# A change to a kernel

A Trainium2 kernel in raw Bass. Each change is traced through the code before it is run; then its result is given, and at the end why.

## The inputs

From the reference program:

~~~python
kernel_name = 'mk_seq_preln_d4_jaxref_r8_61da82'
~~~

The reference program's inputs, by name, type and shape:

~~~text
L0_attn_x: float32 [4, 512, 128]
L0_attn_Wq: float32 [128, 128]
L0_attn_Wk: float32 [128, 128]
L0_attn_Wv: float32 [256, 128]
L0_attn_Wg: float32 [256, 128]
L0_attn_Wgk1: float32 [32, 128]
L0_attn_Wgk2: float32 [128, 32]
L0_attn_bgk2: float32 [128]
L0_attn_Wout: float32 [128, 256]
L0_attn_rms_w: float32 [64]
L0_ffn_w_gate: float32 [16, 128]
L0_ffn_w1_e: float32 [16, 64, 128]
L0_ffn_w3_e: float32 [16, 64, 128]
L0_ffn_w2_e: float32 [16, 128, 64]
L0_ffn_w1_s: float32 [128, 128]
L0_ffn_w3_s: float32 [128, 128]
L0_ffn_w2_s: float32 [128, 128]
L1_attn_q_a: float32 [16, 128, 64]
L1_attn_q_b: float32 [16, 64, 8]
L1_attn_k_a: float32 [16, 128, 64]
L1_attn_k_b: float32 [16, 64, 8]
L1_attn_v_w: float32 [128, 128]
L1_attn_v_b: float32 [128]
L1_attn_o_w: float32 [128, 128]
L1_attn_o_b: float32 [128]
L1_ffn_up: float32 [8, 256, 128]
L1_ffn_gate: float32 [8, 256, 128]
L1_ffn_down: float32 [8, 128, 256]
L1_ffn_router: float32 [8, 128]
L1_ffn_w_up_s: float32 [256, 128]
L1_ffn_w_gate_s: float32 [256, 128]
L1_ffn_w_down_s: float32 [128, 256]
L2_attn_ln1_g: float32 [128]
L2_attn_ln1_b: float32 [128]
L2_attn_ln2_g: float32 [128]
L2_attn_ln2_b: float32 [128]
L2_attn_ca_sub_w: float32 [2, 384, 128]
L2_attn_ca_Wl_w: float32 [1, 2]
L2_attn_ca_W_w: float32 [384, 128]
L2_attn_ca_B_w: float32 [384, 128]
L2_attn_ca_sub_b: float32 [2, 384]
L2_attn_ca_Wl_b: float32 [1, 2]
L2_attn_ca_W_b: float32 [384]
L2_attn_ca_B_b: float32 [384]
L2_attn_cp_sub_w: float32 [2, 128, 128]
L2_attn_cp_Wl_w: float32 [1, 2]
L2_attn_cp_W_w: float32 [128, 128]
L2_attn_cp_B_w: float32 [128, 128]
L2_attn_cp_sub_b: float32 [2, 128]
L2_attn_cp_Wl_b: float32 [1, 2]
L2_attn_cp_W_b: float32 [128]
L2_attn_cp_B_b: float32 [128]
L2_attn_cf_sub_w: float32 [2, 512, 128]
L2_attn_cf_Wl_w: float32 [1, 2]
L2_attn_cf_W_w: float32 [512, 128]
L2_attn_cf_B_w: float32 [512, 128]
L2_attn_cf_sub_b: float32 [2, 512]
L2_attn_cf_Wl_b: float32 [1, 2]
L2_attn_cf_W_b: float32 [512]
L2_attn_cf_B_b: float32 [512]
L2_attn_cm_sub_w: float32 [2, 128, 512]
L2_attn_cm_Wl_w: float32 [1, 2]
L2_attn_cm_W_w: float32 [128, 512]
L2_attn_cm_B_w: float32 [128, 512]
L2_attn_cm_sub_b: float32 [2, 128]
L2_attn_cm_Wl_b: float32 [1, 2]
L2_attn_cm_W_b: float32 [128]
L2_attn_cm_B_b: float32 [128]
L2_ffn_w1_w: float32 [512, 128]
L2_ffn_w1_s: float32 [512]
L2_ffn_w2_w: float32 [512, 128]
L2_ffn_w2_s: float32 [512]
L2_ffn_h1_w: float32 [512, 512]
L2_ffn_h1_s: float32 [512]
L2_ffn_h2_w: float32 [512, 512]
L2_ffn_h2_s: float32 [512]
L2_ffn_w3_w: float32 [128, 512]
L2_ffn_w3_s: float32 [128]
L3_attn_Wq: float32 [1024, 128]
L3_attn_bq: float32 [1024]
L3_attn_Wk: float32 [1024, 128]
L3_attn_bk: float32 [1024]
L3_attn_Wv: float32 [1024, 128]
L3_attn_bv: float32 [1024]
L3_attn_Wo: float32 [128, 1024]
L3_attn_bo: float32 [128]
L3_ffn_wg: float32 [128, 8]
L3_ffn_w1: float32 [8, 128, 512]
L3_ffn_b1: float32 [8, 512]
L3_ffn_w2: float32 [8, 512, 128]
L3_ffn_b2: float32 [8, 128]
~~~

## The kernel

This version passes the check below. Parts that the changes do not touch are left out, as marked.

~~~python
from contextlib import ExitStack
import concourse.bass as bass
from concourse import mybir
import numpy as np
STAGES = (0, 1, 2, 3, 4, 5, 6, 7)
ALU = mybir.AluOpType
ACT = mybir.ActivationFunctionType
AX = mybir.AxisListType
F32 = mybir.dt.float32
F32R = mybir.dt.float32r
BF16 = mybir.dt.bfloat16
U32 = mybir.dt.uint32
P = 128
B, S, D = 4, 512, 128
TPC = S // P
NT = B * TPC
T = B * S
# ... lines 18 to 27 left out
        self.eng, self.sem, self.base, self.total, self.n = eng, sem, base, total, 0
# ... lines 29 to 39 left out
class Shared:
    def __init__(self, nc, ctx, weights, extra):
        self.nc, self.weights, self.extra = nc, weights, extra
        self.x = ctx.enter_context(nc.sbuf_tensor("x_resid", [P, NT, D], F32))
        self.xnT = ctx.enter_context(nc.sbuf_tensor("xnT", [P, T], F32))
        self.ident = ctx.enter_context(nc.sbuf_tensor("ident", [P, P], F32))
        self.identb = ctx.enter_context(nc.sbuf_tensor("identb", [P, P], BF16))
        self.mhalf = ctx.enter_context(nc.sbuf_tensor("mhalf", [P, NT], F32))
# ... lines 48 to 56 left out
    def sem(self, name):
        s = self.sems.enter_context(self.nc.semaphore(name))
        self.fresh.append(s)
        return s
# ... lines 61 to 71 left out
    def spare(self, ctx, name, stage, n):
# ... lines 73 to 78 left out
        return ctx.enter_context(self.nc.sbuf_tensor(name, [P, n], F32))[:, :]
# ... lines 80 to 96 left out
class LayerNorm:
    def __init__(self, sh, ctx, tag, ps=None, src=None, keep=None, affine=None, split=False):
# ... lines 99 to 103 left out
        self.sh, self.ps, self.keep, self.affine = sh, ps, keep, affine
        self.src = sh.x if src is None else src
        sb = lambda n, shape: ctx.enter_context(nc.sbuf_tensor(f"{tag}_{n}", shape, F32))
        sem = lambda n: sh.sem(f"{tag}_{n}")
        self.stats = sb("ln_stats", [P, NT, 6])
        self.mv = sb("ln_mv", [P, NT, 2])
        self.rstd = sb("ln_rstd", [P, NT])
# ... lines 111 to 116 left out
    def vector(self, dve):
        nc = self.sh.nc
        for t in range(NT):
# ... lines 120 to 123 left out
        dve.wait_ge(self.s_stats, NT)
        nc.vector.bn_aggr(self.mv[:, NT - 1, :], self.stats[:, NT - 1, :]).then_inc(self.s_mv, 1)
        for t in range(NT):
# ... lines 127 to 150 left out
    def low_part_by(self, maker, eng, c):
# ... lines 152 to 154 left out
        maker.tensor_tensor(self.lo[:, cs], self.sh.xnT[:, cs], self.hi[:, cs].bitcast(F32),
# ... lines 156 to 168 left out
    def turned(self, pe, c, ps=None):
# ... lines 170 to 173 left out
        for i in range(TPC):
            pe.wait_ge(self.s_xn, c * TPC + i + 1)
            last = self.sh.nc.tensor.transpose(ps[:, i * P:(i + 1) * P], self.xn_tile(c, i),
                                               self.sh.ident[:, :])
        last.then_inc(self.s_T, 1)
    def copied(self, act, c, ps=None):
        nc = self.sh.nc
        act.wait_ge(self.s_T, c + 1)
        dst, ps = self.sh.xnT[:, c * S:(c + 1) * S], self.ps[c % 2][:, :] if ps is None else ps
# ... lines 183 to 210 left out
    def scalar(self, which=None):
# ... lines 212 to 218 left out
def ranks(nc, st, rank, s, before, gt, eq, parts=(0, 1, 2)):
# ... lines 220 to 242 left out
def gated_linear_attention(sh, stage, heads=4, dk=32, dv=64, rank=32, gate_norm=32.0, rms_eps=1e-5):
# ... lines 244 to 249 left out
    with ExitStack() as ctx:
        sb = lambda m, shape, dt=F32: ctx.enter_context(nc.sbuf_tensor(f"{tag}_{m}", shape, dt))
        sem = lambda m: sh.sem(f"{tag}_{m}")
        bank = lambda m, n=1: ctx.enter_context(nc.psum_tensor(f"{tag}_{m}", [P, n, S], F32))
# ... lines 254 to 269 left out
        it, ij = sb("iota_t", [P, W], mybir.dt.int32), sb("iota_j", [P, W], mybir.dt.int32)
# ... lines 271 to 407 left out
        def _(pe):
# ... lines 409 to 415 left out
            def project(c):
                pe.wait_ge(ln.ready, c + 1)
                xc = sh.xnT[:, cols(c)]
# ... lines 419 to 437 left out
            def values(c):
                for i in range(TPC):
                    ps = take("vg", c, i)
                    at = c * S + i * P
                    nc.tensor.matmul(ps, sh.xnT[:, at:at + P], w["wvg"], start=True, stop=True).then_inc(s_vg, 1)
# ... lines 443 to 480 left out
            def to_end(c):
                ps = take("kd", c)
                pe.wait_ge(s_zkq, (c + 1) * NF)
                for i in range(TPC):
                    last = nc.tensor.transpose(ps[:, i * P:(i + 1) * P], zkq[:, LAST, i * P:(i + 1) * P], sh.ident[:, :])
# ... lines 486 to 518 left out
            def turn_o(c):
                pe.wait_ge(s_og, c + 1)
                for i in range(TPC):
                    for k in range(2):
                        last = nc.tensor.transpose(ps_o[:, k, i * P:(i + 1) * P], og[:, i, k * P:(k + 1) * P], sh.ident[:, :])
# ... lines 524 to 533 left out
            def turn_half(k):
                pe.wait_ge(s_og, B + k)
                for i in range(TPC)[two(k)]:
                    for n in range(2):
                        last = nc.tensor.transpose(ps_a[:, n, i * P:(i + 1) * P], og[:, i, n * P:(n + 1) * P], sh.ident[:, :])
# ... lines 539 to 920 left out
def route_groups(nc, st, part, s, comb, before, gt, eq, small, groups=4, top_groups=2, top=4):
# ... lines 922 to 958 left out
def routed_ffn(sh, stage, n_exp, f_exp, f_shared, score_func, route, part_steps):
# ... lines 960 to 966 left out
    with ExitStack() as ctx:
        sb = lambda n, shape, dt=F32: ctx.enter_context(nc.sbuf_tensor(f"{tag}_{n}", shape, dt))
        sem = lambda n: sh.sem(f"{tag}_{n}")
        bank = lambda n, shape=(P, S), dt=F32: ctx.enter_context(nc.psum_tensor(f"{tag}_{n}", list(shape), dt))
# ... lines 971 to 991 left out
        scores = sb("scores", [P, NT, n_exp])
# ... lines 993 to 995 left out
        before = sb("before", [P, n_exp, n_exp], BF16)
# ... lines 997 to 1039 left out
        def _(pe):
            pe.wait_ge(sh.wsem[stage], 16)
            def logits(first, n):
                pe.wait_ge(ln.ready, first + n)
                out = ps_logits(first, n)
                for t in range(n * TPC):
                    at = (first * TPC + t) * P
                    last = nc.tensor.matmul(out[:, t, :], sh.xnT[:, at:at + P], w["router"], start=True, stop=True)
# ... lines 1048 to 1096 left out
            def turn_y(c):
                pe.wait_ge(s_yT, c + 1)
                pe.wait_ge(s_combT, min(c + 2, B))
                for i in range(TPC):
                    last = nc.tensor.transpose(ps_route[:, i * P:(i + 1) * P], yT[:, i * P:(i + 1) * P],
                                               sh.ident[:, :])
# ... lines 1103 to 1122 left out
        def _(act):
# ... lines 1124 to 1133 left out
            nc.scalar.activation(scores[:, TPC:NT, :], ps_logits(1, B - 1), score_func).then_inc(s_scores, 1)
# ... lines 1135 to 1216 left out
def ternary_ffn(sh, stage, hid=512):
    nc, w, tag = sh.nc, sh.w(stage), f"s{stage}"
    n = hid // P
    with ExitStack() as ctx:
        sb = lambda m, shape, dt=F32: ctx.enter_context(nc.sbuf_tensor(f"{tag}_{m}", shape, dt))
        sem = lambda m: sh.sem(f"{tag}_{m}")
        bank = lambda m, shape=(P, S): ctx.enter_context(nc.psum_tensor(f"{tag}_{m}", list(shape), F32))
        ps_a = [bank(f"a{i}") for i in range(2)]
        ps_b = [bank(f"b{i}") for i in range(2)]
        ps_y = [bank(f"y{i}", (P, TPC, D)) for i in range(2)]
# ... lines 1227 to 1278 left out
        def _(pe):
            pe.sem_inc(s_p1, 1)
            pe.sem_inc(s_y, 1)
# ... lines 1282 to 1284 left out
            for c in range(B):
# ... lines 1286 to 1322 left out
                for k in range(n):
                    pe.wait_ge(s_h2, c * n + k + 1)
                    for i in range(TPC):
                        last = nc.tensor.matmul(ps_y[0][:, i, :], h2[:, k, i * P:(i + 1) * P], w3s[:, k, :],
# ... lines 1327 to 1353 left out
        def _(dve):
            dve.sem_inc(s_h0, 1)
            dve.sem_inc(s_x, 1)
# ... lines 1357 to 1366 left out
            for c in range(B):
# ... lines 1368 to 1386 left out
                nc.vector.tensor_tensor(sh.x[:, tiles(c), :], sh.x[:, tiles(c), :], ps_y[0][:, :, :],
# ... lines 1388 to 1431 left out
def causal_attention(sh, stage, ctx, ln, probs, p1, p2, po, pm, wst, qk_bias, s_wst, wv, wo, v_bias, o_bias, scale,
# ... lines 1433 to 1436 left out
    sem = lambda m: sh.sem(f"{tag}_{m}")
# ... lines 1438 to 1475 left out
    def _(pool):
# ... lines 1477 to 1489 left out
        pool.wait_ge(ln.s_xn, NT)
# ... lines 1491 to 1517 left out
    def _(pe):
# ... lines 1519 to 1535 left out
        def values(item):
            c = item[1]
            odd_bank(item)
            for i in range(TPC):
                last = nc.tensor.matmul(pm[:, i * P:(i + 1) * P], sh.xnT[:, c * S + i * P:c * S + (i + 1) * P], wv,
# ... lines 1541 to 1553 left out
        def max_transposes(item):
# ... lines 1555 to 1557 left out
            for i in range(TPC):
                last = nc.tensor.transpose(pm[:, i * P:(i + 1) * P],
                                           wide[:, q % 2, i, :, :].rearrange("p x r -> p (x r)"), sh.ident[:, :])
# ... lines 1561 to 1587 left out
        def turn(q):
            pe.wait_ge(s_oq, q + 1)
            for i in range(TPC):
                last = nc.tensor.transpose(po[:, i * P:(i + 1) * P], oq[:, i * P:(i + 1) * P], sh.ident[:, :])
            last.then_inc(s_turn, 1)
        def turn_out(item):
            odd_bank(item)
            pe.wait_ge(s_norm, QUADS * (item[1] + 1))
            for i in range(TPC):
                last = nc.tensor.transpose(pm[:, i * P:(i + 1) * P], o[:, i, :], sh.ident[:, :])
# ... lines 1598 to 1735 left out
def low_rank_attention(sh, stage):
    nc, w, tag = sh.nc, sh.w(stage), f"s{stage}"
    R = 64
    with ExitStack() as ctx:
        bank = lambda m, shape=(P, S): ctx.enter_context(nc.psum_tensor(f"{tag}_{m}", list(shape), F32))
# ... lines 1741 to 1785 left out
def generated_attention(sh, stage):
    nc, w, tag = sh.nc, sh.w(stage), f"s{stage}"
    width = sum(n for _, n in L2_SEGMENTS)
    with ExitStack() as ctx:
        bank = lambda m, shape=(P, S): ctx.enter_context(nc.psum_tensor(f"{tag}_{m}", list(shape), F32))
        sem = lambda m: sh.sem(f"{tag}_{m}")
# ... lines 1792 to 1809 left out
        def params_vector(dve):
            outer.vector(dve)
            dve.wait_ge(outer.s_xn, NT)
# ... lines 1813 to 1856 left out
def generated_mlp(sh, stage, hid=512):
# ... lines 1858 to 1860 left out
    with ExitStack() as ctx:
        sb = lambda m, shape, dt=F32: ctx.enter_context(nc.sbuf_tensor(f"{tag}_{m}", shape, dt))
        sem = lambda m: sh.sem(f"{tag}_{m}")
        bank = lambda m, shape=(P, S): ctx.enter_context(nc.psum_tensor(f"{tag}_{m}", list(shape), F32))
        ps_h = [bank(f"h{i}") for i in range(4)]
        ps_y = [bank(f"y{i}", (P, TPC, D)) for i in range(2)]
# ... lines 1867 to 1882 left out
        def _(pe):
            pe.sem_inc(s_y, 1)
            ln.turned(pe, 0)
            for c in range(B):
                pe.wait_ge(ln.ready, c + 1)
                for f in range(n):
                    pe.wait_ge(s_gelu, 1 + c * n + f)
                    nc.tensor.matmul(ps_h[f][:, :], gen["cf_w"][:, f * P:(f + 1) * P], sh.xnT[:, cols(c)],
# ... lines 1891 to 1894 left out
                for k in range(n):
                    pe.wait_ge(s_gelu, 4 + c * n + k + 1)
                    for i in range(TPC):
                        last = nc.tensor.matmul(ps_y[0][:, i, :], h[:, k, i * P:(i + 1) * P],
# ... lines 1899 to 1902 left out
        def _(act):
            act.sem_inc(s_gelu, 4)
# ... lines 1905 to 1915 left out
        def _(dve):
            dve.sem_inc(s_x, 1)
# ... lines 1918 to 1922 left out
            for c in range(B):
                dve.wait_ge(s_bias, c + 1)
                dve.wait_ge(s_y, 1 + c + 1)
                nc.vector.tensor_tensor(sh.x[:, tiles(c), :], sh.x[:, tiles(c), :], ps_y[0][:, :, :],
                                        ALU.add).then_inc(s_x, 1)
def generated_block(sh, stage):
    nc = sh.nc
    with ExitStack() as ctx:
        sh.hs = ctx.enter_context(nc.sbuf_tensor("hs", [P, NT, D], F32))
# ... lines 1932 to 1957 left out
def full_attention(sh, stage, heads=16, dh=64):
# ... lines 1959 to 1962 left out
    with ExitStack() as ctx:
        sb = lambda m, shape, dt=F32: ctx.enter_context(nc.sbuf_tensor(f"{tag}_{m}", shape, dt))
        sem = lambda m: sh.sem(f"{tag}_{m}")
        bank = lambda m, n=1: ctx.enter_context(nc.psum_tensor(f"{tag}_{m}", [P, n, S], F32))
# ... lines 1967 to 1982 left out
        acc = sh.xnT[:, :].rearrange("p (g x n) -> p g x n", g=2, x=2)
# ... lines 1984 to 2065 left out
        def _(pe):
# ... lines 2067 to 2076 left out
            for item in plan:
# ... lines 2078 to 2111 left out
                elif what == "maxT":
# ... lines 2113 to 2115 left out
                    nc.tensor.transpose(ps[:, 0:P], negmax[:, g % 2, :, :].rearrange("p x r -> p (x r)"),
                                        sh.ident[:, :]).then_inc(s_maxT, 1)
# ... lines 2118 to 2212 left out
        def _(dve):
            for item in plan:
# ... lines 2215 to 2222 left out
                elif what == "scaled":
                    if item[1] == 0:
                        nc.vector.tensor_tensor(one_of[:, :], sh.ident[:, 0:TPC], sh.ident[:, dh:dh + TPC],
# ... lines 2226 to 2259 left out
                elif what == "norm":
                    g = item[1]
                    c, n = divmod(g, PAIRS)
                    dve.wait_ge(s_pv, g + 1)
                    dve.wait_ge(s_rec, TPC * (g + 1))
                    if c and n == 0:
                        dve.wait_ge(s_y, TPC * c)
                    nc.vector.tensor_tensor(oT[:, n, :], po, recip[:, :], ALU.mult).then_inc(s_norm, 1)
                elif what == "out":
                    _, c, i = item
                    t = c * TPC + i
                    dve.wait_ge(s_y, t + 1)
                    dve.wait_ge(s_bias, c + 1)
                    nc.vector.tensor_tensor(sh.x[:, t, :], sh.x[:, t, :], pj[fills[item] % 2][:, 0:D],
                                            ALU.add).then_inc(s_x, 1)
def dispatched_ffn(sh, stage, n_exp=8, hid=512, top=2):
    nc, w, tag = sh.nc, sh.w(stage), f"s{stage}"
    cap = top * (-(-T // n_exp))
    slots = n_exp * cap
    U = top * NT
    n_up, n_slot = hid // P, cap // P
    assert cap == S
    GROUP, K16 = 4, top * n_exp
    with ExitStack() as ctx:
        sb = lambda m, shape, dt=F32: ctx.enter_context(nc.sbuf_tensor(f"{tag}_{m}", shape, dt))
        sem = lambda m: sh.sem(f"{tag}_{m}")
        bank = lambda m: ctx.enter_context(nc.psum_tensor(f"{tag}_{m}", [P, S], F32))
        ps_t = [bank(f"turned{i}") for i in range(2)]
        ps_up = [bank(f"up{i}") for i in range(2)]
        ps_y = [bank(f"y{i}") for i in range(2)]
        ps_route, ps_count = [bank("route"), ps_up[0]], [bank("count"), ps_up[1]]
        ROW = D + 1
        disp, outs = sh.disp, sh.outs
        assert slots == SLOTS7
        xn = sb("xn", [P, NT, ROW])
        ln = LayerNorm(sh, ctx, tag, ps_t, keep=xn[:, :, 0:D])
        token_i = sb("token_int", [P, NT], mybir.dt.int32)
        slot_i = sb("slot_int", [P, n_slot], mybir.dt.int32)
        slot = sb("slot", [P, n_slot])
        slot_first = sb("first_slots", [P, n_exp])
        second = sb("second_choice", [P, n_exp, n_slot])
        place = sb("place", [P, 2, n_slot])
        place_i = sb("place_int", [P, 2, n_slot], U32)
        tri = sb("tri", [P, P], BF16)
        ones = sb("ones", [P, P], BF16)
        before = sb("before", [P, n_exp, n_exp])
        base = sb("slot_base", [P, n_exp])
        spare_i = sb("spare_int", [P, U], mybir.dt.int32)
        spare = sb("spare", [P, U])
        probs = sb("probs", [P, NT, n_exp])
        stat = sb("stat", [P, NT])
        rank = sb("rank", [P, TPC, n_exp])
        gt = sb("gt", [P, TPC, n_exp, n_exp])
        eq = sb("eq", [P, TPC, n_exp, n_exp])
        chosen = sb("chosen", [P, NT, top, n_exp], BF16)
        slot_of = sb("slot_in_expert", [P, NT, top, n_exp])
        run = sb("counts_so_far", [P, top, n_exp])
        limit = sb("slot_limit", [P, n_exp])
        kept, picked = sb("kept", [P, NT, n_exp]), sb("picked", [P, NT, n_exp])
        weighted = sb("weighted", [P, NT, top, n_exp])
        gate = sb("gate", [P, U])
        total = sb("gate_sum", [P, NT])
        valid = sb("valid", [P, U])
        where = sb("where", [P, U])
        idx = sb("idx", [P, U], U32)
        rows = sb("rows", [P, 3, n_slot, ROW])
        rowsT = sb("rowsT", [P, 2, S])
        hidden = sb("hidden", [P, 2, n_up, S])
        y = sb("y", [P, 2, n_slot, D])
        back = sb("back", [P, U, D])
        w1, w2 = sb("w1", [P, n_exp * hid]), sb("w2", [P, n_exp * hid])
        b2 = sb("b2", [P, n_exp * D])
        s_w1, s_w2 = sem("w1_loaded"), sem("w2_b2_loaded")
        s_const = sem("constants_made")
        s_number, s_place, s_placed = sem("numbers_made"), sem("place_steps"), sem("places_ready")
        s_before, s_base = sem("before_made"), sem("base_made")
        s_logits, s_less, s_exp, s_chosen, s_count = (sem("logits_ready"), sem("logits_less_max"), sem("exp_done"),
                                                      sem("choices_ready"), sem("counts_ready"))
        s_route, s_idx, s_second = sem("route_steps"), sem("first_idx_ready"), sem("second_idx_ready")
        s_put, s_rows, s_turn, s_rowsT = sem("rows_put"), [sem(f"rows_loaded{i}") for i in range(3)], sem("rows_transposed"), sem("rowsT_ready")
        s_up, s_hidden, s_down, s_y = sem("up_done"), sem("hidden_ready"), sem("down_done"), sem("y_ready")
        s_out, s_x = [sem(f"y_stored{i}") for i in range(2)], sem("x_steps")
        s_back = [sem(f"rows_back{i}") for i in range(U // GROUP)]
        groups = [k * B + c for c in range(B) for k in range(top)]
        block = ctx.enter_context(nc.Block())
        @block.sync
        def _(sp):
            sh.load_next(sp, stage)
            n = n_exp * hid
            sp.dma_start(w1[:, :], sh.extra[stage][:, 0:n]).then_inc(s_w1, 16)
            sp.dma_start(w2[:, :], sh.extra[stage][:, n:2 * n]).then_inc(s_w2, 16)
            sp.dma_start(b2[:, :], sh.extra[stage][:, 2 * n:]).then_inc(s_w2, 16)
            sp.wait_ge(s_put, 16 * U)
            for e in range(n_exp):
                if e >= 3:
                    sp.wait_ge(s_turn, e - 2)
                    sp.wait_ge(s_placed, e - 2)
                sp.dma_start(rows[:, e % 3, :, :], disp[e * cap:(e + 1) * cap].rearrange(
                    "(t p) d -> p t d", p=P)).then_inc(s_rows[e % 3], 16)
            for half in s_out:
                sp.wait_ge(half, 16 * n_slot * n_exp // 2)
            for g in groups:
                at = g * GROUP
                sp.dma_start(back[:, at:at + GROUP, :], outs[at * P:(at + GROUP) * P].rearrange(
                    "(t p) d -> p t d", p=P)).then_inc(s_back[g], 16)
        @block.gpsimd
        def _(pool):
            ln.rstd_of(pool, 0)
            nc.gpsimd.memset(ones[:, :], 1.0).then_inc(s_const, 1)
            nc.gpsimd.memset(tri[:, :], 1.0).then_inc(s_const, 1)
            nc.gpsimd.memset(run[:, 1, :], 0.0).then_inc(s_const, 1)
            nc.gpsimd.iota(spare_i[:, :], pattern=[[P, U]], base=slots, channel_multiplier=1).then_inc(s_const, 1)
            nc.gpsimd.iota(token_i[:, :], pattern=[[P, NT]], base=0, channel_multiplier=1).then_inc(s_number, 1)
            nc.gpsimd.iota(slot_i[:, :], pattern=[[P, n_slot]], base=0, channel_multiplier=1).then_inc(s_number, 1)
            ln.rstd_of(pool, 1)
            make_before(nc, pool, before, n_exp, s_before)
            pool.wait_ge(s_const, 4)
            nc.gpsimd.affine_select(out=tri[:, :], in_=tri[:, :], compare_op=ALU.is_gt, fill=0.0, base=0,
                                    pattern=[[1, P]], channel_multiplier=-1).then_inc(s_const, 1)
            ln.rstd_of(pool, 2)
            ln.rstd_of(pool, 3)
            def put(u):
                nc.gpsimd.indirect_dma_start(disp, bass.IndirectOffsetOnAxis(ap=idx[:, u:u + 1], axis=0),
                                             xn[:, u % NT, :], None).then_inc(s_put, 16)
            pool.wait_ge(sh.slots_cleared, 32)
            for c in range(B):
                pool.wait_ge(s_idx, c + 1)
                for t in range(c * TPC, (c + 1) * TPC):
                    put(t)
            pool.wait_ge(s_second, 1)
            for t in range(NT):
                put(NT + t)
            for e in range(n_exp):
                pool.wait_ge(s_placed, e + 1)
                pool.wait_ge(s_y, e + 1)
                for i in range(n_slot):
                    nc.gpsimd.indirect_dma_start(outs, bass.IndirectOffsetOnAxis(ap=place_i[:, e % 2, i:i + 1], axis=0),
                                                 y[:, e % 2, i, :], None).then_inc(s_out[e % 2], 16)
        @block.tensor
        def _(pe):
            pe.wait_ge(sh.wsem[stage], 16)
            def route(c):
                logits = ps_route[c % 2][:, 0:TPC * n_exp].rearrange("p (t e) -> p t e", t=TPC)
                pe.wait_ge(ln.ready, c + 1)
                if c >= 2:
                    pe.wait_ge(s_less, c - 1)
                for i, t in enumerate(range(c * TPC, (c + 1) * TPC)):
                    last = nc.tensor.matmul(logits[:, i, :], sh.xnT[:, t * P:(t + 1) * P], w["wg"],
                                            start=True, stop=True)
                last.then_inc(s_logits, 1)
            def count(c):
                pe.wait_ge(s_chosen, c + 1)
                if c == 0:
                    pe.wait_ge(s_const, 5)
                if c >= 2:
                    pe.wait_ge(s_idx, c - 1)
                ps, n = ps_count[c % 2], TPC * K16
                flat = chosen[:, c * TPC:(c + 1) * TPC, :, :].rearrange("p t k e -> p (t k e)")
                nc.tensor.matmul(ps[:, 0:n], tri[:, :], flat, start=True, stop=False, skip_group_check=True)
                for i in range(1, TPC):
                    nc.tensor.matmul(ps[:, i * K16:n], ones[:, :], flat[:, 0:n - i * K16], start=False,
                                     stop=(i == TPC - 1), skip_group_check=True)
                for i in range(TPC):
                    last = nc.tensor.matmul(ps[:, n:n + K16], ones[:, :], flat[:, i * K16:(i + 1) * K16],
                                            start=(i == 0), stop=(i == TPC - 1), skip_group_check=True)
                last.then_inc(s_count, 1)
            ln.turned(pe, 0)
            route(0)
            for c in range(1, B):
                ln.turned(pe, c)
                route(c)
                count(c - 1)
            count(B - 1)
            def turn(e):
                pe.wait_ge(s_rows[e % 3], 16 * (e // 3 + 1))
                if e >= 2:
                    pe.wait_ge(s_rowsT, e - 1)
                for i in range(n_slot):
                    last = nc.tensor.transpose(ps_t[e % 2][:, i * P:(i + 1) * P], rows[:, e % 3, i, 0:D], sh.ident[:, :])
                last.then_inc(s_turn, 1)
            def up(e):
                pe.wait_ge(s_rowsT, e + 1)
                for f in range(n_up):
                    m = e * n_up + f
                    if m >= 2:
                        pe.wait_ge(s_hidden, m - 1)
                    nc.tensor.matmul(ps_up[m % 2][:, :], w1[:, m * P:(m + 1) * P], rowsT[:, e % 2, :],
                                     start=True, stop=True).then_inc(s_up, 1)
            def down(e):
                pe.wait_ge(s_hidden, (e + 1) * n_up)
                if e >= 2:
                    pe.wait_ge(s_y, e - 1)
                for i in range(n_slot):
                    for f in range(n_up):
                        m = e * n_up + f
                        last = nc.tensor.matmul(ps_y[e % 2][:, i * P:(i + 1) * P], hidden[:, e % 2, f, i * P:(i + 1) * P],
# ... lines 2456 to 2461 stand in the diff
            for e in range(n_exp):
                up(e)
                if e + 1 < n_exp:
                    turn(e + 1)
                if e >= 1:
                    down(e - 1)
            down(n_exp - 1)
        @block.scalar
        def _(act):
            act.wait_ge(sh.wsem[stage], 16)
            for c in range(B):
                ln.copied(act, c)
                act.wait_ge(s_less, c + 1)
                mine = probs[:, c * TPC:(c + 1) * TPC, :]
                nc.scalar.activation(mine, mine, ACT.Exp).then_inc(s_exp, 1)
            for e in range(n_exp):
                act.wait_ge(s_turn, e + 1)
                if e >= 2:
                    act.wait_ge(s_up, (e - 1) * n_up)
                nc.scalar.copy(rowsT[:, e % 2, :], ps_t[e % 2][:, :]).then_inc(s_rowsT, 1)
                for f in range(n_up):
                    m = e * n_up + f
                    act.wait_ge(s_up, m + 1)
                    if e >= 2 and f == 0:
                        act.wait_ge(s_down, e - 1)
                    nc.scalar.activation(hidden[:, e % 2, f, :], ps_up[m % 2][:, :], ACT.Relu,
                                         bias=w["b1"][:, m:m + 1]).then_inc(s_hidden, 1)
        @block.vector
        def _(dve):
            st = Steps(dve, s_route, 0, ROUTE_DISPATCH_STEPS)
            wide = lambda a: a.unsqueeze(2).broadcast_to([P, a.shape[1], n_exp])
            every = lambda a, n: a.unsqueeze(1).broadcast_to([P, n] + list(a.shape[1:]))
            def less_max(c):
                dve.wait_ge(s_logits, c + 1)
                ts = slice(c * TPC, (c + 1) * TPC)
                logits = ps_route[c % 2][:, 0:TPC * n_exp].rearrange("p (t e) -> p t e", t=TPC)
                st.then(nc.vector.tensor_reduce(stat[:, ts], logits, AX.X, ALU.max))
                nc.vector.tensor_tensor(probs[:, ts, :], logits, wide(stat[:, ts]), ALU.subtract).then_inc(s_less, 1)
            def choose(c):
                ts = slice(c * TPC, (c + 1) * TPC)
                mine = probs[:, ts, :]
                dve.wait_ge(s_exp, c + 1)
                st.then(nc.vector.tensor_reduce(stat[:, ts], mine, AX.X, ALU.add))
                st.then(nc.vector.reciprocal(stat[:, ts], stat[:, ts]))
                st.then(nc.vector.tensor_tensor(mine, mine, wide(stat[:, ts]), ALU.mult))
                if c == 0:
                    dve.wait_ge(s_before, 2)
                ranks(nc, st, rank[:, :, :], mine, before[:, :, :], gt[:, :, :, :], eq[:, :, :, :])
                for k in range(top):
                    st.did(nc.vector.tensor_scalar(chosen[:, ts, k, :], rank[:, :, :], float(k), None, ALU.is_equal))
                st.wait()
                dve.sem_inc(s_chosen, 1)
            def keep(ts, k):
                n = ts.stop - ts.start
                us = slice(k * NT + ts.start, k * NT + ts.stop)
                st.then(nc.vector.tensor_tensor(kept[:, ts, :], slot_of[:, ts, k, :], every(limit[:, :], n), ALU.is_lt))
                st.then(nc.vector.tensor_tensor(kept[:, ts, :], kept[:, ts, :], chosen[:, ts, k, :], ALU.mult))
                st.did(nc.vector.tensor_tensor(picked[:, ts, :], kept[:, ts, :], slot_of[:, ts, k, :], ALU.mult))
                st.then(nc.vector.tensor_reduce(valid[:, us], kept[:, ts, :], AX.X, ALU.add))
                st.did(nc.vector.tensor_reduce(where[:, us], picked[:, ts, :], AX.X, ALU.add))
                st.then(nc.vector.scalar_tensor_tensor(out=gate[:, us], in0=valid[:, us], scalar=-1.0, in1=spare[:, us],
                                                       op0=ALU.add, op1=ALU.mult))
                st.then(nc.vector.tensor_tensor(where[:, us], where[:, us], gate[:, us], ALU.subtract))
                return nc.vector.tensor_copy(idx[:, us], where[:, us])
            def give_slots(c):
                ts = slice(c * TPC, (c + 1) * TPC)
                dve.wait_ge(s_count, c + 1)
                within = ps_count[c % 2][:, 0:TPC * K16].rearrange("p (t k e) -> p t k e", t=TPC, k=top)
                st.then(nc.vector.tensor_tensor(slot_of[:, ts, :, :], within, every(run[:, :, :], TPC), ALU.add))
                st.did(nc.vector.tensor_tensor(run[:, :, :], run[:, :, :], ps_count[c % 2][:, TPC * K16:(TPC + 1) * K16].rearrange(
                    "p (k e) -> p k e", k=top), ALU.add))
                keep(ts, 0).then_inc(s_idx, 1)
            ln.stats_of(dve, 0)
            for e in range(n_exp):
                nc.vector.memset(base[:, e:e + 1], float(e * cap)).then_inc(s_base, 1)
                nc.vector.memset(run[:, 0, e:e + 1], float(e * cap)).then_inc(s_base, 1)
                nc.vector.memset(limit[:, e:e + 1], float((e + 1) * cap) - 0.5).then_inc(s_base, 1)
            ln.scaled(dve, 0)
            ln.stats_of(dve, 1)
            dve.wait_ge(s_number, 2)
# ... lines 2542 to 2561 left out
            st.then(nc.vector.tensor_tensor(slot_of[:, :, 1, :], slot_of[:, :, 1, :], every(run[:, 0, :], NT), ALU.add))
            keep(slice(0, NT), 1).then_inc(s_second, 1)
            dve.wait_ge(s_second, 1)
            by_choice = lambda a: a.rearrange("p (k t) -> p t k", k=top)
            st.then(nc.vector.tensor_tensor(weighted[:, :, :, :], chosen[:, :, :, :],
                                            probs[:, :, :].unsqueeze(2).broadcast_to([P, NT, top, n_exp]), ALU.mult))
            st.then(nc.vector.tensor_reduce(by_choice(gate[:, :]), weighted[:, :, :, :], AX.X, ALU.add))
            st.then(nc.vector.tensor_tensor(total[:, :], gate[:, 0:NT], gate[:, NT:], ALU.add))
            st.then(nc.vector.reciprocal(total[:, :], total[:, :]))
            for k in range(top):
                st.did(nc.vector.tensor_tensor(gate[:, k * NT:(k + 1) * NT], gate[:, k * NT:(k + 1) * NT], total[:, :],
# ... lines 2573 to 2583 left out
            for e in range(n_exp):
# ... lines 2585 to 2590 left out
                nc.vector.tensor_tensor(y[:, e % 2, :, :], ps_y[e % 2][:, :].rearrange("p (t d) -> p t d", t=n_slot),
# ... lines 2592 to 2594 left out
            for n, u in enumerate(g * GROUP + i for g in groups for i in range(GROUP)):
                if u % GROUP == 0:
                    dve.wait_ge(s_back[u // GROUP], 16)
                if u >= NT:
                    dve.wait_ge(s_x, n - GROUP + 1)
                nc.vector.scalar_tensor_tensor(out=sh.x[:, u % NT, :], in0=back[:, u, :], scalar=gate[:, u:u + 1],
                                               in1=sh.x[:, u % NT, :], op0=ALU.mult, op1=ALU.add).then_inc(s_x, 1)
ROUTE_DISPATCH_STEPS = 96
def program(nc, x_in, weights, extra, out):
    with ExitStack() as ctx:
        sh = Shared(nc, ctx, weights, extra)
        sem = lambda n: ctx.enter_context(nc.semaphore(n))
        s_x, s_zero, s_id, s_half, s_out = (sem("x_loaded"), sem("ident_cleared"), sem("ident_made"),
                                            sem("mhalf_made"), sem("x_stored"))
        with nc.Block() as block:
# ... lines 2610 to 2617 left out
            def _(pool):
                nc.gpsimd.memset(sh.mhalf[:, :], -0.5).then_inc(s_half, 1)
                for n, m in enumerate((sh.ident, sh.identb)):
# ... lines 2621 to 2738 left out
~~~

## The check

Each version is built for the chip and then run in the instruction-level simulator with its race detector on. The run must end, and the outputs must be finite and agree with the reference within bounds. A version can fail by a data race, a semaphore race, a deadlock, NaN or inf, wrong values, a read of memory that it has not written, or a refusal by the build. The simulator fills memory that was never written with NaN and refuses most reads of bytes that still belong to an earlier tile.

## Change 1, to the kernel above

~~~diff
--- before.py
+++ after.py
@@ -2456,6 +2456,9 @@
                                                 w2[:, m * D:(m + 1) * D], start=(f == 0 and i == 0),
                                                 stop=(f == n_up - 1), skip_group_check=True)
                 last.then_inc(s_down, 1)
+            pe.wait_ge(s_put, 16 * (U - 5))
+            for _ in range(6):
+                nc.tensor.matmul(ps_y[0][:, :], sh.ident[:, :], sh.xnT[:, 0:S], start=True, stop=True)
             turn(0)
             pe.wait_ge(s_w1, 16)
             pe.wait_ge(s_w2, 32)
~~~

### Trace

1. The diff has one hunk, on the tensor queue between the end of `down`'s definition and `turn(0)`.
 - `pe.wait_ge(s_put, 16 * (U - 5))` adds a tensor-engine wait on the semaphore of the scatter DMAs.
 - The loop of six adds `matmul(ps_y[0][:, :], sh.ident[:, :], sh.xnT[:, 0:S], start=True, stop=True)`. It writes PSUM bank `ps_y[0]` and reads `ident` and columns 0 to 511 of `xnT`. No semaphore is incremented.

2. Numbers: `NT = B * TPC` is 4 * 4 = 16, `U = top * NT` is 32, and the wait value is 16 * 27 = 432. The final total is 32 * 16 = 512, which `sp.wait_ge(s_put, 16 * U)` uses.

3. Are the six matmuls legal? `ident` is [128, 128] F32 and the `xnT` slice is [128, 512] F32, both in SBUF. The output is [P, S] F32, 512 columns, 2 KiB, exactly one bank. Stationary and moving operands have the same dtype. This closes by the declarations.

4. Who wrote the operands? `xnT[:, 0:512]` comes from `ln.copied(act, 0)`. The tensor queue already passed `pe.wait_ge(ln.ready, c + 1)` in `route(0)` and read `sh.xnT[:, t * P:(t + 1) * P]` for t = 0 to 3. The four printed `copied` calls write chunks 0 to 3 once each, so chunk 0 is not rewritten during the experts. `ident` was already the operand of `ln.turned(pe, 0)`. The reads close.

5. Does anything else touch `ps_y[0]` at that time? The routing aliases are `ps_route` (own bank and `ps_up[0]`) and `ps_count` (own bank and `ps_up[1]`); neither uses `ps_y`. The vector engine reads `ps_y[e % 2]` for expert 0, a product of `down(0)` signalled by `last.then_inc(s_down, 1)`; the exact wait is in lines left out. `down(0)` comes after the six matmuls on the same queue, and the Trainium skill's tensor engine page says matmuls start and complete in program order. Its first matmul has `start=(f == 0 and i == 0)`, which clears the bank's written bits, so the filler is overwritten across all 512 columns: i = 0 clears, and i = 1 to 3 find clear bits at f = 0. The values stay right.

6. Can the new wait hang? Puts 0 to 15 need `s_idx` 1 to 4, and puts 16 to 31 need `s_second`. Their printed tensor-engine prerequisites are `count(0)` to `count(3)`, all issued before the new wait. Nothing the puts need is seen to lie behind it, so 432 is reached.

7. Which increments meet 432? The pool runs four trips: `pool.wait_ge(s_idx, c + 1)`, then four `put(t)`. It then runs `pool.wait_ge(s_second, 1)` and sixteen `put(NT + t)` with no wait between them. Each is an `indirect_dma_start(...).then_inc(s_put, 16)`. The pool never waits on `s_put`, so puts 16 to 31 can all be in flight together, and even earlier ones may be unfinished.

8. Is the 27th put's completion what 432 means? The Trainium skill's DMA page says that SWDGE posts +1 from each of 16 engines that finish independently, and that DMAs through the same engine are not ordered. It warns that when two DMAs in flight share a semaphore, a later one's increments can fill an earlier one's count. So 432 may be met by puts 0 to 26, or by puts 0 to 25 plus parts of puts 26 to 31, as 27 full sets or as a mixture. The increments that satisfy the wait are not fixed. For the puts' increments of `s_put`, queue position on the pool is issue order only, so it does not close this.

9. Do the other visible waits share that shape? `sp.wait_ge(s_put, 16 * U)` takes the whole total, so only all 32 together meet it. `s_w2` is waited at 32, its whole total. `s_rows[e % 3]` is reused only after `s_turn` proves the former load was consumed. `s_back` has one semaphore per load, and `s_out` is waited by the sync queue at each half's total. The new wait is different: a partial count over concurrent DMAs.

10. Does harmless use excuse it? The matmuls read nothing that the puts write, and the puts' `xn` and `idx` are not written by them. No data race or wrong value follows from an early pass. The check, however, also fails a version for a wait that different increments can meet, whatever the wait protects.

11. Forecast: operands, bank use, progress and values all close. What remains is `pe.wait_ge(s_put, 432)` with up to 16 or more unordered increments of 16 outstanding towards 512. That ambiguity is in the program on every schedule, so a semaphore race is the expected first failure. The remaining doubt is whether the detector treats completions of one pool queue as ordered, in which case the version would pass.

Verdict before the run: it fails with a semaphore race (chance of passing: 19 in 100).

### Result

The version failed with a semaphore race.

~~~text
SemaphoreRace: PE (I-19255) waits for semaphore $180 s7_rows_put >= 432, which can be met by Pool (I-18946) (incremented it to 16), Pool (I-18949) (incremented it to 32), Pool (I-18952) (incremented it to 48), Pool (I-18955) (incremented it to 64), Pool (I-18959) (incremented it to 80), Pool (I-18962) (incremented it to 96), Pool (I-18965) (incremented it to 112), Pool (I-18968) (incremented it to 128), Pool (I-18972) (incremented it to 144), Pool (I-18975) (incremented it to 160), Pool (I-18978) (incremented it to 176), Pool (I-18981) (incremented it to 192), Pool (I-18985) (incremented it to 208), Pool (I-18988) (incremented it to 224), Pool (I-18991) (incremented it to 240), Pool (I-18994) (incremented it to 256), Pool (I-18998) (incremented it to 272), Pool (I-19001) (incremented it to 288), Pool (I-19004) (incremented it to 304), Pool (I-19007) (incremented it to 320), Pool (I-19010
~~~

## Trying a fix

Steps 8 and 9 found this: I-19255 is the added wait on `s7_rows_put` for 432, and the Pool entries, cut after 304, are the puts. Let the wait count all 32, hence 512; moving the six matmuls alone would not cure a partial count.

~~~diff
--- before.py
+++ after.py
@@ -2457,5 +2457,5 @@
                                                 stop=(f == n_up - 1), skip_group_check=True)
                 last.then_inc(s_down, 1)
-            pe.wait_ge(s_put, 16 * (U - 5))
+            pe.wait_ge(s_put, 16 * U)
             for _ in range(6):
                 nc.tensor.matmul(ps_y[0][:, :], sh.ident[:, :], sh.xnT[:, 0:S], start=True, stop=True)
~~~

All 32 puts give exactly 512, so every increment is counted and none is left to stand in for another. The sync queue already waits for the same total. No put needs anything behind the tensor wait, so no deadlock is seen. The six matmuls still run before `turn(0)`, which waits for the first row load anyway. A second fault in `ps_y[0]` hidden by the first is the small remaining risk, since some lines are left out. Chance of passing: 93 in 100.

The patched version passed the check.

The patched version passed, so the full total closes the reported race and uncovered no second fault in the simulator; it was not run on a chip. The patch cures the wait itself. It gives up starting the six matmuls while some scatters are still in flight, but keeps them before `turn(0)`. One slip in the try: "cut after 304" is wrong, as the last whole entry shown is 320.

## Why change 1 failed

The Trainium skill's DMA page gives the rule's ground: scatters in flight finish on up to 16 engines independently. Where a wait for at least a count takes only part of what DMAs in flight add to one semaphore, an uncounted increment is safe only when it is ordered after the wait or after the increments that were counted. Here the later puts had neither order. Before the change, the only printed wait on `s_put` took the whole total, so no increment was left over.

A chip would not be harmed by an early pass: the six matmuls read `sh.ident` and `sh.xnT`, which no put writes, and `down(0)` later overwrites `ps_y[0]`. The real reader of the scattered rows still waits for `16 * U`. Only the checker objects.

The trace in hindsight. Step 8 decided it, with step 7's count of unguarded puts. Step 9 is right that `s_w2` is waited at its whole total of 32, and that `sp.wait_ge(s_put, 16 * U)` takes the whole total of 512. Step 7's "The pool never waits on `s_put`" holds for the printed Pool code. Step 5 left the vector engine's wait to lines left out, and step 6 rested on printed prerequisites only; the patched version's pass supports both in the simulator. The doubt in step 11 is settled for this wait: the detector does not treat the puts' increments of `s_put` as ordered among themselves.

To carry over. When a change adds a wait for part of the total that several DMAs in flight add to one semaphore, check that every increment the wait does not count is ordered after the wait or after the increments that it counts; being issued on one queue does not order the DMAs' completions, and the check applies even if the work behind the wait needs none of their data.
